# A change to a kernel

A Trainium2 kernel in raw Bass for eight cores. Each change is traced through the code before it is run; then its result is given, and at the end why.

## The inputs

From the reference program:

~~~python
kernel_name = 'mk_seq_postln_d1_jaxref_2048_4cf0e2'
def setup_inputs(seed: int = 0):
    np.random.seed(seed)
    _w = jnp.asarray
    def _L0_attn_setup():
        import jax, jax.numpy as jnp
        import numpy as np
        DIM = 2048
        H = 16
        KV = 4
        D = DIM // H
        G = H // KV
        ROPE_MAX = 2048
        def _rope_cache():
            inv_freq = 1.0 / 10000.0 ** (jnp.arange(0, D, 2, dtype=jnp.float32) / D)
            t = jnp.arange(ROPE_MAX, dtype=jnp.float32)
            freqs = jnp.einsum('i,j->ij', t, inv_freq)
            emb = jnp.concatenate([freqs, freqs], axis=-1)
            return (jnp.cos(emb)[None, None], jnp.sin(emb)[None, None])
        def _rotate_half(x):
            x1, x2 = jnp.split(x, 2, axis=-1)
            return jnp.concatenate([-x2, x1], axis=-1)
        key = jax.random.key(seed)
        ks = jax.random.split(key, 9)
        s = 0.02
        return {'x': jax.random.normal(ks[0], (2, 2048, DIM), dtype=jnp.float32), 'wq': jax.random.normal(ks[1], (DIM, DIM), dtype=jnp.float32) * s, 'bq': jax.random.normal(ks[2], (DIM,), dtype=jnp.float32) * s, 'wk': jax.random.normal(ks[3], (D * KV, DIM), dtype=jnp.float32) * s, 'bk': jax.random.normal(ks[4], (D * KV,), dtype=jnp.float32) * s, 'wv': jax.random.normal(ks[5], (D * KV, DIM), dtype=jnp.float32) * s, 'bv': jax.random.normal(ks[6], (D * KV,), dtype=jnp.float32) * s, 'wo': jax.random.normal(ks[7], (DIM, DIM), dtype=jnp.float32) * s, 'bo': jax.random.normal(ks[8], (DIM,), dtype=jnp.float32) * s}
    _L0_attn_in = _L0_attn_setup()
    def _L0_ffn_setup():
        import jax, jax.numpy as jnp
        import numpy as np
        QMAX = 127.0
        EPS = 1e-08
        def _quant_dequant(v, axis):
            scale = jnp.max(jnp.abs(v), axis=axis, keepdims=True) / QMAX
            scale = jnp.maximum(scale, EPS)
            q = jnp.clip(jnp.round(v / scale), -QMAX, QMAX)
            return q * scale
        def _ste(v, axis):
            return v + jax.lax.stop_gradient(_quant_dequant(v, axis) - v)
        key = jax.random.key(seed)
        k1, k2, k3 = jax.random.split(key, 3)
        H, I = (2048, 5632)
        x = jax.random.normal(k1, (4, 2048, H), dtype=jnp.float32)
        w_gate_up = jax.random.normal(k2, (2 * I, H), dtype=jnp.float32) * H ** (-0.5)
        w_down = jax.random.normal(k3, (H, I), dtype=jnp.float32) * I ** (-0.5)
        return {'x': x, 'w_gate_up': w_gate_up, 'w_down': w_down}
    _L0_ffn_in = _L0_ffn_setup()
    _d = {
        "L0_attn_x": _L0_attn_in["x"],
        "L0_attn_wq": _L0_attn_in["wq"],
        "L0_attn_bq": _L0_attn_in["bq"],
        "L0_attn_wk": _L0_attn_in["wk"],
        "L0_attn_bk": _L0_attn_in["bk"],
        "L0_attn_wv": _L0_attn_in["wv"],
        "L0_attn_bv": _L0_attn_in["bv"],
        "L0_attn_wo": _L0_attn_in["wo"],
        "L0_attn_bo": _L0_attn_in["bo"],
        "L0_ffn_w_gate_up": _L0_ffn_in["w_gate_up"],
        "L0_ffn_w_down": _L0_ffn_in["w_down"],
    }
    _x0 = _d["L0_attn_x"]
    _d["L0_attn_x"] = jax.random.normal(jax.random.fold_in(jax.random.key(seed), 1), (4, 4096, 2048), dtype=_x0.dtype)
    del _x0
    return _d
~~~

## The kernel

This version passes the check below. Parts that the changes do not touch are left out, as marked.

~~~python
import contextlib
import numpy as np
import ml_dtypes
import concourse.bass as bass
import concourse.mybir as mybir
from concourse.bass_utils import run_bass_kernel_spmd
F32 = mybir.dt.float32
BF16 = mybir.dt.bfloat16
F16 = mybir.dt.float16
I32 = mybir.dt.int32
AF = mybir.ActivationFunctionType
ALU = mybir.AluOpType
AX = mybir.AxisListType
# ... lines 14 to 16 left out
        self.S, self.C, self.I, self.H, self.KV, self.TG = (4096, 2048, 5632,
                                                            16, 4, 1024)
        self.T = self.S // 2
        self.D = 128
        self.NC = self.C // 128
# ... lines 22 to 24 left out
        self.NI = self.I // 128
        self.NT = self.T // 128
        self.G = self.H // self.KV
        self.NOB = self.C // 512
def host_consts(cfg):
    D, H, G, TG = cfg.D, cfg.H, cfg.G, cfg.TG
# ... lines 31 to 42 left out
    u = np.arange(TG)[None, :]
    p = np.arange(128)[:, None]
# ... lines 45 to 52 stand in the diff
    for g in range(NG):
# ... lines 54 to 59 left out
class Mem:
    def __init__(self, nc, es, cfg):
        self.nc, self.es = nc, es
        S, T, C, I, H, KV, HD, TG = (cfg.S, cfg.T, cfg.C, cfg.I, cfg.H,
                                     cfg.KV, cfg.D, cfg.TG)
        NC, NS, NG, NI, NT = cfg.NC, cfg.NS, cfg.NG, cfg.NI, cfg.NT
        KVD = KV * HD
        def dram(name, shape, dtp=F32, kind="ExternalInput"):
            return nc.dram_tensor(name, shape, dtp, kind=kind).ap()
        self.xb_d = dram("xb", [8, 4, 128, 2048])
        self.xown_d = dram("x_own", [T, C])
        self.wq_d = dram("wqb", [H, 128, 2048])
# ... lines 72 to 78 stand in the diff
        self.bv_d = dram("bv_r", [1, KVD])
        self.bo_d = dram("bo_r", [1, C])
        self.beta_d = dram("beta", [128, NG * NS])
# ... lines 82 to 88 stand in the diff
        self.x2_d = dram("x2_d", [T, C], BF16, "Internal")
        self.h_d = dram("h_d", [NT, 128, I], F32, "Internal")
        self.w2T_d = dram("w2T_d", [NC, 128, I], BF16, "Internal")
        self.rrow_d = dram("rrow_d", [2, 8, 128], F32, "Internal")
        BASE = 16512
        R2 = 65536
        CO = 131072
        R3 = CO + 4960
        def at(name, off, cols, dtp):
            return nc.alloc_sbuf_tensor_at(name, [128, cols], dtp,
                                           offset=BASE + off)
        co = [CO]
        def const(name, cols, dtp=F32, size=4):
            t = at(name, co[0], cols, dtp)
            co[0] += (cols * size + 31) // 32 * 32
            assert co[0] <= R3
            return t
# ... lines 106 to 112 stand in the diff
        self.esel = const("esel", 64, BF16, 2)
        self.bk = const("bk_s", KV)
# ... lines 115 to 123 left out
        self.qsc = const("qsc", 16)
        self.c1536 = const("c1536", 1)
# ... lines 126 to 133 left out
        self.banks = [self.pS[0][:, 0:512], self.pS[0][:, 512:1024],
                      self.pS[1][:, 0:512], self.pS[1][:, 512:1024],
                      self.pV[:, 0:512], self.pV[:, 512:1024]]
        self.pMh = [self.pM[:, 0:512], self.pM[:, 512:1024]]
# ... lines 138 to 162 left out
        self.xqT = at("xqT", R2, NC * T, BF16)
# ... lines 164 to 167 left out
                    at("ati1", R3 + 53248, 2048, BF16)]
# ... lines 169 to 180 stand in the diff
                    at("wT11", R3 + 36864, C, BF16)]]
        self.rowb = at("rowb", R3 + 20480, T, F32)
        self.hmax = at("hmax", R3 + 40960, T, F32)
        self.w2Ts = at("w2Ts", R3 + 49152, I, BF16)
        self.sg = [at(f"sgl{i}", R3 + 60416 + i * 2048, 512, F32)
                   for i in range(2)]
        self.hab = [at(f"hab{i}", R3 + 64512 + i * 2048, 512, F32)
# ... lines 188 to 205 stand in the diff
        self.slab = [at("slab0", 0, HW * 4, BF16),
# ... lines 207 to 221 left out
    def sem(self, name):
        return self.es.enter_context(self.nc.semaphore(name))
    def sems(self, name, n):
        return [self.sem(f"{name}{i}") for i in range(n)]
# ... lines 226 to 234 left out
def _program(nc, es, cfg, m):
    T, C, I, H, KV = cfg.T, cfg.C, cfg.I, cfg.H, cfg.KV
    NC, NS, NG, NMIX, NI, NT, NOB, G4 = (cfg.NC, cfg.NS, cfg.NG, cfg.NMIX,
                                         cfg.NI, cfg.NT, cfg.NOB, cfg.G)
    TG, S = cfg.TG, cfg.S
    KVD = KV * cfg.D
    NH = NG * H
    NK = NH * NS
    LAG = 3
    NST = 4 * NI
    L = NI - 1
# ... lines 246 to 249 left out
    banks, pMh = m.banks, m.pMh
# ... lines 251 to 263 left out
    w2s0 = [(NST - 24) * b // NC + 4 for b in range(NC)]
# ... lines 265 to 271 stand in the diff
            for j in range(4)]
# ... lines 273 to 275 left out
    def rbuf(r):
        return 0 if r == 1 else r % 4
    def qbuf(r):
        return 0 if r == 1 else r % 2
    def rbuf_before(r):
# ... lines 281 to 286 stand in the diff
        if level == len(levels):
            levels.append(None)
# ... lines 289 to 323 left out
    tile_done = {p: step_of[p, 3] + 1 for p in range(NI)}
    ld_st = m.sems("ld_st", 3)
    ld_const = m.sem("ld_const")
    ld_tab = m.sem("ld_tab")
    ld_wq = m.sems("ld_wq", 2)
    st_rr = m.sems("st_rr", 2)
    ld_rcp = m.sem("ld_rcp")
    st_at = m.sems("st_at", 2)
    cast_wo = m.sem("cast_wo")
    ld_wo = m.sem("ld_wo")
    ld_at = m.sems("ld_at", 2)
    ld_bo = m.sem("ld_bo")
    ld_xt = m.sems("ld_xt", 2)
    st_x2 = m.sem("st_x2")
# ... lines 338 to 343 stand in the diff
    ld_x2 = m.sems("ld_x2", 6)
    st_out = m.sems("st_out", 4)
# ... lines 346 to 351 left out
    p_s = m.sem("p_s")
# ... lines 353 to 364 stand in the diff
    a_wkv = m.sem("a_wkv")
    a_k = m.sem("a_k")
    a_exp = m.sem("a_exp")
# ... lines 368 to 375 stand in the diff
    a_abs = m.sem("a_abs")
# ... lines 377 to 394 left out
    v_pv = m.sem("v_pv")
# ... lines 396 to 400 left out
    v_yn = m.sem("v_yn")
# ... lines 402 to 418 stand in the diff
    v_hs = m.sem("v_hs")
# ... lines 420 to 436 left out
    def sync(e):
# ... lines 438 to 453 left out
        for cc in range(4):
# ... lines 455 to 462 left out
        for cc in range(4):
            stage("v", 0, cc, m.wv_d[cc])
        for cc in range(4):
            load_x(1, cc)
# ... lines 467 to 473 stand in the diff
        def inverse_sums(n):
            r8 = m.rr[0:8, (n % 2) * 128:(n % 2 + 1) * 128]
            row = m.rrow_d[n % 2]
# ... lines 477 to 479 left out
            e.dma_start(out=row, in_=r8).then_inc(st_rr[n % 2], 16)
# ... lines 481 to 516 left out
        def load_xt(tt):
            if tt >= 2:
                e.wait_ge(a_x2, tt - 1)
# ... lines 520 to 522 left out
        def load_w1(r):
            if r >= 2 * NI:
                return
            before = rbuf_before(r)
# ... lines 527 to 534 stand in the diff
            if b:
                e.wait_ge(a_w2q, b)
# ... lines 537 to 541 left out
        for tt in range(NT):
            if tt + 2 < NT:
                e.wait_ge(p_wo, 4 * (tt + 1))
                load_at(tt + 2)
            if tt == NT - 1:
                e.wait_ge(p_wo, 4 * NT)
# ... lines 548 to 553 stand in the diff
            if tt + 2 < NT:
# ... lines 555 to 559 left out
            if tt == 6:
                e.wait_ge(v_at, NH)
# ... lines 562 to 567 stand in the diff
            e.dma_start(out=m.h_d[k * 4:k * 4 + 4, :, p * 128:(p + 1) * 128]
                        .rearrange("q p t -> p q t"),
                        in_=m.hst[s % 4][:].rearrange("p (q t) -> p q t",
                                                      t=128)).then_inc(
                            st_h[s % 4], 16)
# ... lines 573 to 582 left out
        def load_h(n):
# ... lines 584 to 591 left out
            e.dma_start(out=m.hraw[n % 2][:],
                        in_=m.h_d[tt][:, hf * HW:(hf + 1) * HW]).then_inc(
                            ld_h[n % 2], 16)
# ... lines 595 to 620 stand in the diff
                load_slab(0)
            if ee == 2:
# ... lines 623 to 628 left out
            if ee == 7:
                e.wait_ge(p_gu, NST)
# ... lines 631 to 653 left out
        for n, (tg, ob, hf) in enumerate(seq):
# ... lines 655 to 680 left out
    def tensor(e):
        free = [None, None]
        def wait_free(i):
            if free[i] is not None:
                e.wait_ge(free[i][0], free[i][1])
# ... lines 686 to 730 left out
        def q_proj(n, i0, i1):
            g = n // H
            for i in range(i0, min(i1, 2 * NC)):
# ... lines 734 to 743 left out
                if c == NC - 1:
                    mm.then_inc(p_q, 1)
                    free[th] = (v_qp, 2 * n + th + 1)
# ... lines 747 to 753 stand in the diff
                     m.qpre[:, th * 512:(th + 1) * 512], start=True,
# ... lines 755 to 763 left out
        for cc in range(4):
            for kv in range(KV):
                k_mm(0, kv, range(cc * 4, cc * 4 + 4))
        for cc in range(4):
# ... lines 768 to 774 left out
        for cc in range(4):
            for kv in range(KV):
                k_mm(1, kv, range(cc * 4, cc * 4 + 4))
        for tt in range(4):
# ... lines 779 to 852 left out
        for k in range(NK):
# ... lines 854 to 873 left out
            if k >= LAG and j != LAG - 1:
# ... lines 875 to 893 stand in the diff
                e.wait_ge(v_xr, k)
            for j in range(4):
# ... lines 896 to 918 stand in the diff
            e.wait_ge(ld_at[tt % 2], 16 * (tt // 2 + 1))
            for ob in range(NOB):
# ... lines 921 to 928 left out
                i.then_inc(p_wo, 1)
                if ob == 0 and tt in (6, 10, 14):
# ... lines 931 to 961 stand in the diff
            for j in range(4):
# ... lines 963 to 967 left out
            free[0] = (v_hs, 5 * g4 + 1)
        def row(job):
# ... lines 970 to 975 stand in the diff
            i.then_inc(p_row, 1)
# ... lines 977 to 1012 stand in the diff
                    if s >= 3:
                        e.wait_ge(v_h, s - 2)
                    elif s == 0:
# ... lines 1016 to 1022 stand in the diff
                                 m.xqT[:, c * T + k * 512:
                                       c * T + (k + 1) * 512],
# ... lines 1025 to 1032 stand in the diff
                free[0] = (v_xr, 4)
# ... lines 1034 to 1037 left out
        for n, (tg, ob, hf) in enumerate(seq):
# ... lines 1039 to 1065 left out
    def vector(e):
# ... lines 1067 to 1154 left out
        for tt in range(4):
# ... lines 1156 to 1216 left out
        def rows_at(n):
# ... lines 1218 to 1221 left out
            e.tensor_tensor(m.ato[n % 2][:], m.pvraw[:], m.rcp[:],
                            ALU.mult).then_inc(v_at, 1)
        n_mask = 0
        for k in range(NK):
            n, j = divmod(k, NS)
            g, kb = n // H, order[n // H][j]
            if g * NMIX <= kb < (g + 1) * NMIX:
                off = (kb - g * NMIX) * 128
# ... lines 1230 to 1236 stand in the diff
            if n:
# ... lines 1238 to 1273 left out
        tree_last(NH - 1)
# ... lines 1275 to 1336 stand in the diff
            if k == 3:
                e.wait_ge(st_x2, 16 * NT)
            e.wait_ge(v_sx, 4 * k + 4)
            if k:
                e.wait_ge(p_xr, k)
                e.wait_ge(v_xr, k)
# ... lines 1343 to 1352 left out
        for tt in range(NT):
            y = m.xt[tt % 2]
            for ob in range(NOB):
                yb = y[:, ob * 512:(ob + 1) * 512]
                e.wait_ge(p_wo, 4 * tt + ob + 1)
                if ob == 0:
                    e.wait_ge(g_xt, tt + 1)
                e.tensor_tensor(yb, banks[ob], yb, ALU.add).then_inc(v_y, 1)
# ... lines 1361 to 1363 left out
                if ob == 0 and tt in (6, 10, 14):
# ... lines 1365 to 1381 stand in the diff
# ... lines 1382 to 1385 left out
            e.tensor_scalar(y[:], y[:], m.lnst[:, 0:1], m.lnst[:, 3:4],
                            ALU.subtract, ALU.mult).then_inc(v_yn, 1)
            e.wait_ge(v_yn, tt + 1)
            e.reduce_max(m.lnw[:, 0:1], y[:], axis=AX.X,
                         apply_absolute_value=True).then_inc(v_ym, 1)
            e.wait_ge(v_ym, tt + 1)
            e.tensor_scalar(m.sx_all[:, tt:tt + 1], m.lnw[:, 0:1],
                            1.0 / 127.0, 1e-8, ALU.mult, ALU.max).then_inc(
                                v_sx, 1)
            e.wait_ge(v_sx, tt + 1)
            if tt >= 2:
                e.wait_ge(a_q16, tt - 1)
# ... lines 1398 to 1401 left out
            if tt == 1:
# ... lines 1403 to 1414 stand in the diff
            e.wait_ge(ld_w2, 16 * (b + 1))
            e.reduce_max(m.qsc[:, 8 + part:9 + part],
                         m.w2raw[:, part * hw:(part + 1) * hw], axis=AX.X,
                         apply_absolute_value=True).then_inc(v_w2s, 1)
# ... lines 1419 to 1424 left out
            e.tensor_scalar(m.s2a[:, b:b + 1], m.qsc[:, 10:11], 1.0 / 127.0,
                            1e-8, ALU.mult, ALU.max).then_inc(v_w2s, 1)
            e.wait_ge(v_w2s, done + 4)
            if b:
# ... lines 1429 to 1443 stand in the diff
            if s >= 4:
                e.wait_ge(st_h[s % 4], 16 * (s // 4))
# ... lines 1446 to 1452 stand in the diff
# ... lines 1453 to 1455 left out
                                   ALU.mult).then_inc(v_h, 1)
        def h_max(s):
            k = steps[s][1]
            row = m.hmax[:, k * 512:(k + 1) * 512]
# ... lines 1460 to 1484 left out
        def quant_h(n):
            if n >= 2 * NT:
                return
            tt, hf = hseq[n]
# ... lines 1489 to 1492 left out
            e.tensor_tensor(hr3, hr3, bcast3(
                m.rowb[:, tt * 128:(tt + 1) * 128], HI2),
# ... lines 1495 to 1504 stand in the diff
                nn = seq.index(((tt - 5) // 4, NOB - 1, hf))
                e.wait_ge(p_y, 4 * nn + (tt - 5) % 4 + 1)
            e.tensor_scalar(m.hq[tt % 5][hf][:], hr[:], MAGIC, MAGIC,
                            ALU.add, ALU.subtract).then_inc(v_hq, 1)
        for s in range(NST):
# ... lines 1510 to 1559 stand in the diff
                inner(s - 1)
# ... lines 1561 to 1574 stand in the diff
                x_row(3, pMh[0])
            e.wait_ge(p_gu, s + 1)
            if s >= 2:
                e.wait_ge(a_silu, s - 1)
            e.tensor_tensor(m.gt[s % 2][:], pGU[s % 3][:, 0:512],
                            m.rowb[:, k * 512:(k + 1) * 512],
                            ALU.mult).then_inc(v_gt, 1)
# ... lines 1582 to 1592 left out
        for n, (tg, ob, hf) in enumerate(seq):
# ... lines 1594 to 1643 left out
    def scalar(e):
# ... lines 1645 to 1649 left out
        for cc in range(4):
            cast_w("k", cc, m.wkb)
        for cc in range(4):
# ... lines 1653 to 1662 left out
        for k in range(NK):
# ... lines 1664 to 1675 left out
            e.activation(m.pring[:, (k % 12) * TG:(k % 12 + 1) * TG],
# ... lines 1677 to 1729 stand in the diff
                             a_q16, 1)
            if tt:
# ... lines 1732 to 1745 stand in the diff
        def inner_abs(s):
# ... lines 1747 to 1749 left out
            e.activation(m.hab[s % 2][:], m.hst[s % 4][:], AF.Abs, bias=0.0,
                         scale=1.0).then_inc(a_abs, 1)
# ... lines 1752 to 1759 left out
        def row(job, dst):
            e.wait_ge(p_row, job + 1)
            e.activation(dst, pMh[1], AF.Identity, bias=0.0,
                         scale=1.0).then_inc(a_row, 1)
# ... lines 1764 to 1766 left out
        def h_row(g4):
            e.wait_ge(v_gt, NST - 7 + 2 * g4 + 1)
            row(h_job[g4], m.rowb[:, g4 * 512:(g4 + 1) * 512])
# ... lines 1770 to 1815 stand in the diff
            if s >= 2:
                e.wait_ge(v_h, s - 1)
            e.activation(m.sg[s % 2][:], m.gt[s % 2][:], AF.Silu, bias=0.0,
                         scale=m.s1a[:, 2 * p:2 * p + 1]).then_inc(a_silu, 1)
            if ee == 2:
                e.wait_ge(a_w16, 2 * NI)
# ... lines 1822 to 1825 left out
        for n, (tg, ob, hf) in enumerate(seq):
# ... lines 1827 to 1889 left out
        for tt in range(NT):
# ... lines 1891 to 1901 left out
def make_in_maps(cfg, x, wq, bq_, wk, bk_, wv, bv_, wo, bo_, w1, w2,
# ... lines 1903 to 1905 left out
    cc = np.ascontiguousarray
# ... lines 1907 to 1910 left out
    shared = dict(
        wqb=cc(f(wq).T.reshape(16, 128, cfg.H, cfg.D).transpose(2, 1, 0, 3)
# ... lines 1913 to 1920 stand in the diff
        **consts)
    in_maps = []
    for c in range(n_cores):
        b, hf = divmod(c, 2)
# ... lines 1925 to 1927 left out
        in_maps.append(dict(shared, xb=cc(xb.reshape(8, 4, 128, 2048)),
                            x_own=cc(x[b, r:r + cfg.T]),
                            beta=host_beta(cfg, hf)))
# ... lines 1931 to 1934 left out
    cfg = Cfg()
# ... lines 1936 to 1947 left out
~~~

## The check

Each version is built for the chip and then run in the instruction-level simulator with its race detector on. The run must end, and the outputs must be finite and agree with the reference within bounds. A version can fail by a data race, a semaphore race, a deadlock, NaN or inf, wrong values, a read of memory that it has not written, or a refusal by the build. The simulator fills memory that was never written with NaN and refuses most reads of bytes that still belong to an earlier tile.

## Change 1, to the kernel above

~~~diff
--- before.py
+++ after.py
@@ -45,8 +45,7 @@
     mask = np.exp((u >= p).astype(np.float64)).astype(BF)
     return dict(rts=np.ascontiguousarray(rts.reshape(D, H * D)).astype(BF),
                 mask=np.ascontiguousarray(mask),
-                ident_f=np.eye(128, dtype=np.float32),
-                ident_h=np.eye(128, dtype=np.float32).astype(np.float16))
+                ident_f=np.eye(128, dtype=np.float32))
 def host_beta(cfg, core_half):
     NG, NS, T = cfg.NG, cfg.NS, cfg.T
     beta = np.zeros((128, NG * NS), dtype=np.float32)
@@ -72,7 +71,7 @@
         self.wk_d = dram("wkb", [4, 128, 2048])
         self.wv_d = dram("wvb", [4, 128, 2048])
         self.wo_d = dram("woT", [C, C])
-        self.w1_d = dram("w1b", [2 * NI, 128, C])
+        self.w1_d = dram("w1", [2 * I, C])
         self.w2_d = dram("w2", [C, I])
         self.bq_d = dram("bqT", [128, H])
         self.bk_d = dram("bkT", [128, KV])
@@ -82,7 +81,6 @@
         self.rts_d = dram("rts", [128, H * HD], BF16)
         self.mask_d = dram("mask", [128, TG], BF16)
         self.idf_d = dram("ident_f", [128, 128])
-        self.idh_d = dram("ident_h", [128, 128], F16)
         self.out_d = dram("out", [T, C], F32, "ExternalOutput")
         self.wobf_d = dram("wobf_d", [C, C], BF16, "Internal")
         self.at_d = dram("at_d", [NG, H, 128, TG], BF16, "Internal")
@@ -106,7 +104,6 @@
         self.onesb = const("onesb", 128, BF16, 2)
         self.onesf32 = const("onesf32", 128)
         self.idf32 = const("idf32", 128)
-        self.idf16 = const("idf16", 128, F16, 2)
         self.beta = const("beta_s", NG * NS)
         self.bq = const("bq_s", H)
         self.csc = const("csc", 1)
@@ -169,12 +166,16 @@
         self.q16 = [at("q160", R3 + 63488, C, F16),
                     at("q161", R3 + 67584, C, F16)]
         self.x2b = at("x2b", R3 + 71680, C, BF16)
-        self.rows_tmp = at("rows_tmp", R3 + 18432, 512, F32)
+        self.q16i = [at("q16i0", R3 + 63488, C, BF16),
+                     at("q16i1", R3 + 67584, C, BF16)]
+        self.rows_tmp = at("rows_tmp", R3 + 57344, 512, F32)
         self.wraw = ([at("wraw0", R3, C, F32)] +
                      [at(f"wraw{i}", (i - 1) * 8192, C, F32)
                       for i in (1, 2, 3)])
         self.wq16 = [at("wqh0", R3 + 8192, C, F16),
                      at("wqh1", R3 + 28672, C, F16)]
+        self.wqi = [at("wqi0", R3 + 8192, C, BF16),
+                    at("wqi1", R3 + 28672, C, BF16)]
         self.wT = [[at("wT00", R3 + 12288, C, BF16),
                     at("wT01", R3 + 16384, C, BF16)],
                    [at("wT10", R3 + 32768, C, BF16),
@@ -188,18 +189,9 @@
                     for i in range(2)]
         self.hst = [at(f"hst{i}", R3 + 68608 + i * 2048, 512, F32)
                     for i in range(4)]
-        wmxs = [at(f"wmx{i}", 62464 + i * 512, 128, F32) for i in range(2)]
-        wsps = [at(f"wsp{i}", 63488 + i * 512, 128, F32) for i in range(2)]
-        wrows = [at(f"wrow{i}", 64512 + i * 512, 128, F32)
-                 for i in range(2)]
-        wmx_0 = at("wmx_0", R3 + 16384, 128, F32)
-        wrow_0 = at("wrow_0", R3 + 16896, 128, F32)
-        wsp_0 = at("wsp_0", R3 + 17408, 128, F32)
-        self.wmx = lambda r: wmx_0 if r < 2 else wmxs[r % 2]
-        self.wsp = lambda r: wsp_0 if r < 2 else wsps[r % 2]
-        self.wrow = lambda r: wrow_0 if r < 2 else wrows[r % 2]
         self.w2raw = at("w2raw", 24576, I, F32)
         self.w2q16 = at("w2q16", 47104, I, F16)
+        self.w2qi = at("w2qi", 47104, I, BF16)
         self.gt = [at(f"gt{i}", 58368 + i * 2048, 512, F32)
                    for i in range(2)]
         HW = I // 2
@@ -265,7 +257,8 @@
     w2_at = {}
     for b in range(NC):
         for i in range(9):
-            w2_at.setdefault(w2s0[b] + i + (i > 2), []).append((b, i))
+            w2_at.setdefault(w2s0[b] + i, []).append((b, i))
+    W2C = NI // 4 * 128
     seq = [(tg, ob, hf) for tg in range(NT // 4) for ob in range(NOB)
            for hf in range(2)]
     hseq = [(tg * 4 + j, hf) for tg in range(NT // 4) for hf in range(2)
@@ -281,6 +274,9 @@
         return {0: None, 1: 0, 2: None, 3: None, 4: 1, 5: None}.get(r, r - 4)
     def qbuf_before(r):
         return {0: None, 1: 0, 2: 1, 3: None}.get(r, r - 2)
+    def w1_rows(r):
+        row = r // 2 * 128 + r % 2 * I
+        return slice(row, row + 128)
     tree_l0, tree_add, tree_root, root_buf = {}, {}, {}, {}
     spare, levels, carry = [0, 1, 2, 3], [], None
     def settled(buf, level):
@@ -338,6 +334,9 @@
     ld_w1 = m.sems("ld_w1", 4)
     ld_w2 = m.sem("ld_w2")
     st_w2 = m.sem("st_w2")
+    tr_x = m.sems("tr_x", 2)
+    tr_w1 = m.sems("tr_w1", 2)
+    tr_w2 = m.sem("tr_w2")
     st_h = m.sems("st_h", 4)
     ld_slab = m.sems("ld_slab", 3)
     ld_h = m.sems("ld_h", 2)
@@ -353,12 +352,8 @@
     p_pv = m.sem("p_pv")
     p_sum = m.sem("p_sum")
     p_wo = m.sem("p_wo")
-    p_xT = m.sem("p_xT")
     p_xr = m.sem("p_xr")
-    p_wm = m.sem("p_wm")
-    p_wr = m.sem("p_wr")
     p_gu = m.sem("p_gu")
-    p_w2 = m.sem("p_w2")
     p_hm = m.sem("p_hm")
     p_row = m.sem("p_row")
     p_y = m.sem("p_y")
@@ -368,8 +363,6 @@
     a_sd = m.sem("a_sd")
     a_q16 = m.sem("a_q16")
     a_x2 = m.sem("a_x2")
-    a_wsp = m.sem("a_wsp")
-    a_wrow = m.sem("a_wrow")
     a_w16 = m.sem("a_w16")
     a_w2q = m.sem("a_w2q")
     a_silu = m.sem("a_silu")
@@ -402,17 +395,15 @@
     v_ym = m.sem("v_ym")
     v_sx = m.sem("v_sx")
     v_isx = m.sem("v_isx")
-    v_xT = m.sem("v_xT")
+    v_xi = m.sem("v_xi")
     v_xc = m.sem("v_xc")
     v_xr = m.sem("v_xr")
     v_wm = m.sem("v_wm")
-    v_wx = m.sem("v_wx")
     v_s1 = m.sem("v_s1")
     v_is1 = m.sem("v_is1")
-    v_wml = m.sem("v_wml")
-    v_wT = m.sem("v_wT")
+    v_wi = m.sem("v_wi")
     v_w2s = m.sem("v_w2s")
-    v_w2e = m.sem("v_w2e")
+    v_w2i = m.sem("v_w2i")
     v_gt = m.sem("v_gt")
     v_h = m.sem("v_h")
     v_hm = m.sem("v_hm")
@@ -467,7 +458,6 @@
         e.dma_start(out=m.rts[:], in_=m.rts_d).then_inc(ld_tab, 16)
         e.dma_start(out=m.mask[:], in_=m.mask_d).then_inc(ld_tab, 16)
         e.dma_start(out=m.idf32[:], in_=m.idf_d).then_inc(ld_tab, 16)
-        e.dma_start(out=m.idf16[:], in_=m.idh_d).then_inc(ld_tab, 16)
         for o in range(2, 8):
             for cc in range(4):
                 load_x(o, cc)
@@ -527,8 +517,36 @@
             if before is not None:
                 e.wait_ge(a_w16, before + 1)
             b = rbuf(r)
-            e.dma_start(out=m.wraw[b][:], in_=m.w1_d[r]).then_inc(
-                ld_w1[b], 16)
+            e.dma_start(out=m.wraw[b][:], in_=m.w1_d[w1_rows(r), :]
+                        ).then_inc(ld_w1[b], 16)
+        def turn_w1(r):
+            if r >= 2 * NI:
+                return
+            p = r // 2
+            e.wait_ge(v_wi, r + 1)
+            if p >= 2:
+                e.wait_ge(p_gu, tile_done[p - 2])
+            if r == 2:
+                e.wait_ge(a_x2, NT)
+            e.dma_start_transpose(
+                out=m.wT[p % 2][r % 2][:].rearrange("p (c o) -> p c o",
+                                                    o=128),
+                in_=m.wqi[qbuf(r)][:]).then_inc(tr_w1[r % 2], 16)
+        def turn_x(tt):
+            o = m.xqT[:, tt * 128:]
+            e.wait_ge(v_xi, tt + 1)
+            e.dma_start_transpose(
+                out=bass.AP(o.tensor, o.offset,
+                            [[o.ap[0][0], 128], [T, NC], [1, 128]]),
+                in_=m.q16i[tt % 2][:]).then_inc(tr_x[tt % 2], 16)
+        def turn_w2(b, j):
+            e.wait_ge(v_w2i, b + 1)
+            if j == 0 and b:
+                e.wait_ge(st_w2, 16 * b)
+            e.dma_start_transpose(
+                out=m.w2Ts[:, j * W2C:(j + 1) * W2C].rearrange(
+                    "p (c o) -> p c o", o=128),
+                in_=m.w2qi[:, j * W2C:(j + 1) * W2C]).then_inc(tr_w2, 16)
         def load_w2(b):
             if b >= NC:
                 return
@@ -548,6 +566,8 @@
                 for r in (2, 3, 4, 5):
                     load_w1(r)
                 load_w2(0)
+            if tt:
+                turn_x(tt - 1)
             e.wait_ge(a_x2, tt + 1)
             e.dma_start(out=m.x2_d[tt * 128:(tt + 1) * 128, :],
                         in_=m.x2b[:]).then_inc(st_x2, 16)
@@ -562,6 +582,10 @@
                 load_w1(0)
             if tt == 9:
                 load_w1(1)
+            if tt == 11:
+                turn_w1(0)
+            if tt == 15:
+                turn_w1(1)
         def store_h(s):
             p, k = steps[s]
             e.wait_ge(v_h, s + 1)
@@ -595,26 +619,36 @@
         for s in range(NST):
             p, k = steps[s]
             ee = s - (NST - 8)
-            if s == 2:
+            if s == 0:
+                turn_x(NT - 1)
                 load_w1(6)
-            elif s >= 4 and ee < 0:
+            elif s == 1:
+                turn_w1(2)
+                load_w1(7)
+            elif s == 2:
+                turn_w1(3)
+            elif s >= 4 and p < L - 1:
                 if k == 0:
                     load_w1(2 * p + 6)
+                if k == 1:
+                    turn_w1(2 * p + 2)
+                    load_w1(2 * p + 7)
                 if k == 2:
-                    load_w1(2 * p + 7)
+                    turn_w1(2 * p + 3)
+            if ee == 0:
+                turn_w1(2 * L)
+                turn_w1(2 * L + 1)
             for b, i in w2_at.get(s, ()):
                 if i == 2:
                     load_w2(b + 1)
+                if 4 <= i < 8:
+                    turn_w2(b, i - 4)
                 if i == 8:
-                    e.wait_ge(v_w2e, 6 * b + 6)
+                    e.wait_ge(tr_w2, 64 * (b + 1))
                     e.dma_start(out=m.w2T_d[b], in_=m.w2Ts[:]).then_inc(
                         st_w2, 16)
-            if s >= 2:
+            if s >= 1:
                 store_h(s - 1)
-            if s == 2:
-                load_w1(7)
-            if s == 1:
-                store_h(0)
             if ee == 0:
                 e.wait_ge(a_w16, 2 * NI)
                 e.wait_ge(st_w2, 16 * NC)
@@ -747,7 +781,7 @@
         def q_turn(n, th):
             h = n % H
             if n == 0 and th == 0:
-                e.wait_ge(ld_tab, 64)
+                e.wait_ge(ld_tab, 48)
             e.wait_ge(v_qp, 2 * n + th + 1)
             wait_free(th)
             e.matmul(pMh[th], m.rts[:, h * 128:(h + 1) * 128],
@@ -875,19 +909,6 @@
                 values(k - LAG)
         for i in range(LAG):
             values(NK - LAG + i)
-        def x_transposes(tt):
-            for hf in range(2):
-                b = hf if tt < NT - 1 else 0
-                e.wait_ge(a_q16, tt + 1)
-                wait_free(b)
-                ps = pMh[b].bitcast(F16)
-                for j in range(8):
-                    c = hf * 8 + j
-                    i = e.transpose(ps[:, j * 128:(j + 1) * 128],
-                                    m.q16[tt % 2][:, c * 128:(c + 1) * 128],
-                                    m.idf16[:])
-                i.then_inc(p_xT, 1)
-                free[b] = (v_xT, 2 * tt + hf + 1)
         def x_row(k, tmp, ps):
             e.wait_ge(v_xc, k + 1)
             if k:
@@ -896,23 +917,6 @@
                 i = e.transpose(ps[:, j * 128:(j + 1) * 128],
                                 tmp[:, j * 128:(j + 1) * 128], m.idf32[:])
             i.then_inc(p_xr, 1)
-        slot = [(v_pv, NH), banks[5]]
-        def w_max(r):
-            if r >= 2 * NI:
-                return
-            e.wait_ge(v_wm, r + 1)
-            e.wait_ge(*slot[0])
-            e.transpose(slot[1][:, 0:128], m.wmx(r)[:], m.idf32[:]).then_inc(
-                p_wm, 1)
-            slot[0] = (v_wx, r + 1)
-        def w_row(r):
-            if r >= 2 * NI:
-                return
-            e.wait_ge(a_wsp, r + 1)
-            e.wait_ge(*slot[0])
-            e.transpose(slot[1][:, 0:128], m.wsp(r)[:], m.idf32[:]).then_inc(
-                p_wr, 1)
-            slot[0] = (a_wrow, r + 1)
         e.wait_ge(ld_wo, 16)
         e.wait_ge(a_exp, NK)
         for tt in range(NT):
@@ -931,31 +935,8 @@
                     if tt == 6:
                         e.wait_ge(v_pv, NH)
                     x_row(tt // 4 - 1, m.rows_tmp, banks[4])
-                if ob == 0 and tt == 14:
-                    w_row(1)
-                if ob == 2:
-                    if tt == 8:
-                        w_max(0)
-                    if tt == 12:
-                        w_max(1)
-                    if tt == 9:
-                        w_row(0)
-            if tt:
-                x_transposes(tt - 1)
             if tt == 0:
                 sums(NH - 1)
-        slot[:] = [free[1], pMh[1]]
-        def w2_batch(b, j):
-            nb = min(8, NI - j * 8)
-            e.wait_ge(a_w2q, b + 1)
-            wait_free(0)
-            ps = pMh[0].bitcast(F16)
-            for i in range(nb):
-                c = j * 8 + i
-                t = e.transpose(ps[:, i * 128:(i + 1) * 128],
-                                m.w2q16[:, c * 128:(c + 1) * 128], m.idf16[:])
-            t.then_inc(p_w2, 1)
-            free[0] = (v_w2e, 6 * b + j + 1)
         def h_max(g4):
             wait_free(0)
             e.wait_ge(v_hm, hm_count[g4])
@@ -970,6 +951,8 @@
             e.wait_ge(a_cols, job + 1)
             if job:
                 e.wait_ge(a_row, job)
+            else:
+                wait_free(1)
             for j in range(4):
                 i = e.transpose(pMh[1][:, j * 128:(j + 1) * 128],
                                 m.rtmp[:, j * 128:(j + 1) * 128], m.idf32[:])
@@ -977,36 +960,8 @@
         for s in range(NST):
             p, k = steps[s]
             ee = s - (NST - 8)
-            if s == 2:
-                w_row(2)
-            elif s == 3:
-                w_row(4)
-            elif s >= 4 and ee < 0:
-                if k == 0:
-                    w_max(2 * p + 3)
-                if k == 1:
-                    w_row(2 * p + 3)
-                    if p == L - 2:
-                        w_max(2 * L)
-                if k == 2:
-                    if p == L - 2:
-                        w_row(2 * L)
-                        w_max(2 * L + 1)
-                    else:
-                        w_max(2 * p + 4)
-                if k == 3:
-                    w_row(2 * L + 1 if p == L - 2 else 2 * p + 4)
-            for b, i in w2_at.get(s, ()):
-                if i > 2:
-                    w2_batch(b, i - 3)
             for gu in range(2):
-                if gu and s == 1:
-                    w_max(2)
-                    w_max(3)
-                if gu and s == 2:
-                    w_row(3)
-                    w_max(4)
-                e.wait_ge(v_wT, 2 * p + gu + 1)
+                e.wait_ge(tr_w1[gu], 16 * (p + 1))
                 if gu == 0:
                     if k == 3 or s == 0:
                         e.wait_ge(v_xr, k + 1)
@@ -1016,7 +971,8 @@
                         e.wait_ge(v_y, 4 * NT)
                         e.wait_ge(v_xr, 3)
                     if p == 0:
-                        e.wait_ge(v_xT, 2 * (k * 4 + 3) + 2)
+                        e.wait_ge(tr_x[0], 32 * (k + 1))
+                        e.wait_ge(tr_x[1], 32 * (k + 1))
                 for c in range(NC):
                     i = e.matmul(pGU[s % 3][:, gu * 512:(gu + 1) * 512],
                                  m.wT[p % 2][gu][:, c * 128:(c + 1) * 128],
@@ -1025,8 +981,6 @@
                                  start=(c == 0), stop=(c == NC - 1))
                 if gu:
                     i.then_inc(p_gu, 1)
-            if s == 1:
-                x_transposes(NT - 1)
             if s == 2:
                 wait_free(0)
                 x_row(3, m.hst[3], pMh[0])
@@ -1230,7 +1184,7 @@
                 sl = m.pring[:, (k % 12) * TG + off:(k % 12 + 1) * TG]
                 e.wait_ge(a_exp, k + 1)
                 if n_mask == 0:
-                    e.wait_ge(ld_tab, 64)
+                    e.wait_ge(ld_tab, 48)
                 e.tensor_tensor(sl, sl, m.mask[:, 0:TG - off],
                                 ALU.mult).then_inc(v_mask, 1)
                 n_mask += 1
@@ -1275,62 +1229,30 @@
         def absmax(r):
             if r >= 2 * NI:
                 return
+            q = m.qsc[:, r % 4:r % 4 + 1]
             e.wait_ge(ld_w1[rbuf(r)], 16 * w1_load[r])
-            if r >= 1:
-                e.wait_ge(p_wm, 1 if r == 1 else r - 1)
-            e.reduce_max(m.wmx(r)[:],
-                         m.wraw[rbuf(r)][:].rearrange("p (i k) -> p i k",
-                                                      i=128),
-                         axis=AX.X, apply_absolute_value=True).then_inc(
-                             v_wm, 1)
-        def w_scale(r):
-            if r >= 2 * NI:
-                return
-            bank = banks[5] if r < 2 else pMh[1]
-            q = m.qsc[:, r % 4:r % 4 + 1]
-            e.wait_ge(p_wm, r + 1)
-            e.reduce_max(q, bank[:, 0:128], axis=AX.X).then_inc(v_wx, 1)
-            e.wait_ge(v_wx, r + 1)
+            e.reduce_max(q, m.wraw[rbuf(r)][:], axis=AX.X,
+                         apply_absolute_value=True).then_inc(v_wm, 1)
+            e.wait_ge(v_wm, r + 1)
             e.tensor_scalar(m.s1a[:, r:r + 1], q, 1.0 / 127.0, 1e-8,
                             ALU.mult, ALU.max).then_inc(v_s1, 1)
             e.wait_ge(v_s1, r + 1)
             if r >= 4:
-                e.wait_ge(a_wsp, r - 3)
+                e.wait_ge(a_w16, r - 3)
             e.reciprocal(m.qsc[:, 4 + r % 4:5 + r % 4],
                          m.s1a[:, r:r + 1]).then_inc(v_is1, 1)
-        def quant(r):
+        def w_int(r):
             if r >= 2 * NI:
                 return
-            x = m.wraw[rbuf(r)][:].rearrange("p (i k) -> p i k", i=128)
-            rw = m.wrow(r)[:]
-            e.wait_ge(a_wrow, r + 1)
-            e.wait_ge(v_wm, r + 1)
-            e.tensor_tensor(x, x, bass.AP(rw.tensor, rw.offset,
-                                          [[rw.ap[0][0], 128], [1, 128],
-                                           [0, NC]]),
-                            ALU.mult).then_inc(v_wml, 1)
-        def w_out(r):
-            if r >= 2 * NI:
-                return
-            p = r // 2
+            b = qbuf(r)
             e.wait_ge(a_w16, r + 1)
-            if r == 1:
-                e.wait_ge(p_xr, 3)
-                e.wait_ge(v_xr, 3)
-            if p >= 2:
-                e.wait_ge(p_gu, tile_done[p - 2])
-            e.tensor_scalar(m.wT[p % 2][r % 2][:], m.wq16[qbuf(r)][:],
-                            1536.0, None, ALU.subtract).then_inc(v_wT, 1)
-        def x_transposed(tt):
-            for hf in range(2):
-                b = hf if tt < NT - 1 else 0
-                ps = pMh[b].bitcast(F16)
-                o = m.xqT[:, hf * 8 * T + tt * 128:]
-                dst = bass.AP(o.tensor, o.offset,
-                              [[o.ap[0][0], 128], [T, 8], [1, 128]])
-                e.wait_ge(p_xT, 2 * tt + hf + 1)
-                e.tensor_scalar(dst, ps.rearrange("p (k c) -> p k c", k=8),
-                                1536.0, None, ALU.subtract).then_inc(v_xT, 1)
+            e.tensor_scalar(m.wqi[b][:], m.wq16[b][:], 1536.0, None,
+                            ALU.subtract).then_inc(v_wi, 1)
+        def x_int(tt):
+            b = tt % 2
+            e.wait_ge(a_q16, tt + 1)
+            e.tensor_scalar(m.q16i[b][:], m.q16[b][:], 1536.0, None,
+                            ALU.subtract).then_inc(v_xi, 1)
         def x_cols(k, tmp):
             if k == 0:
                 e.wait_ge(v_at, NH)
@@ -1365,17 +1287,13 @@
                     x_row(tt // 4 - 1, banks[4])
                 if ob == 0 and tt in (5, 9, 13):
                     x_cols(tt // 4 - 1, m.rows_tmp)
+                if ob == 1 and tt:
+                    x_int(tt - 1)
                 if ob == 2:
-                    if tt == 8:
-                        w_scale(0)
-                    if tt == 12:
-                        w_scale(1)
                     if tt == 10:
-                        w_out(0)
-                    if tt == 15:
-                        w_out(1)
-            if tt:
-                x_transposed(tt - 1)
+                        w_int(0)
+                    if tt == 14:
+                        w_int(1)
             e.wait_ge(v_bn, 4 * tt + 4)
             e.bn_aggr(m.lnst[:, 0:2],
                       m.bst[:, 0:24].rearrange("p (a b) -> p a b", b=6)
@@ -1403,12 +1321,8 @@
                 rows_at(NH - 1)
             if tt == 7:
                 absmax(0)
-            if tt == 9:
-                quant(0)
             if tt == 11:
                 absmax(1)
-            if tt == 14:
-                quant(1)
         def w2_scale(b, part):
             hw = I // 2
             done = 5 * b
@@ -1429,15 +1343,10 @@
                 e.wait_ge(a_w2q, b)
             e.reciprocal(m.qsc[:, 11:12], m.s2a[:, b:b + 1]).then_inc(
                 v_w2s, 1)
-        def w2_out(b, j):
-            nb = min(8, NI - j * 8)
-            ps = pMh[0].bitcast(F16)
-            e.wait_ge(p_w2, 6 * b + j + 1)
-            if j == 0 and b:
-                e.wait_ge(st_w2, 16 * b)
-            e.tensor_scalar(m.w2Ts[:, j * 1024:j * 1024 + nb * 128],
-                            ps[:, 0:nb * 128], 1536.0, None,
-                            ALU.subtract).then_inc(v_w2e, 1)
+        def w2_int(b):
+            e.wait_ge(a_w2q, b + 1)
+            e.tensor_scalar(m.w2qi[:], m.w2q16[:], 1536.0, None,
+                            ALU.subtract).then_inc(v_w2i, 1)
         def inner(s):
             p, k = steps[s]
             e.wait_ge(a_silu, s + 1)
@@ -1446,7 +1355,8 @@
                 e.wait_ge(a_abs, s - 3)
             elif s == 0:
                 e.wait_ge(st_x2, 16 * NT)
-                e.wait_ge(p_xT, 2 * NT)
+                e.wait_ge(tr_x[0], 8 * NT)
+                e.wait_ge(tr_x[1], 8 * NT)
             elif s == 3:
                 e.wait_ge(p_xr, 4)
             e.scalar_tensor_tensor(m.hst[s % 4][:],
@@ -1495,10 +1405,10 @@
                 ALU.mult).then_inc(v_hx, 1)
             e.wait_ge(v_hx, n + 1)
             if n < 4:
-                e.wait_ge(p_w2, 6 * NC)
                 e.wait_ge(st_w2, 16 * NC)
             if n == 4:
-                e.wait_ge(a_w16, 2 * NI)
+                e.wait_ge(tr_w1[0], 16 * NI)
+                e.wait_ge(tr_w1[1], 16 * NI)
             if n == 6:
                 e.wait_ge(p_gu, NST)
             if tt >= 5:
@@ -1510,50 +1420,41 @@
             p, k = steps[s]
             ee = s - (NST - 8)
             if s == 0:
-                e.wait_ge(p_wo, 4 * NT)
+                x_int(NT - 1)
                 absmax(2)
                 absmax(3)
+            elif s == 1:
+                w_int(2)
             elif s == 2:
-                quant(2)
+                w_int(3)
             elif s == 3:
-                w_out(2)
-                w_out(3)
-                absmax(5)
-            elif s >= 4 and ee < 0:
+                absmax(4)
+            elif p < L - 2:
                 if k == 0:
-                    w_scale(2 * p + 3)
-                    quant(2 * p + 2)
-                    if p == L - 2:
-                        absmax(2 * L)
+                    w_int(2 * p + 2)
+                    absmax(2 * p + 3)
                 if k == 1:
-                    if p == L - 2:
-                        w_scale(2 * L)
-                        absmax(2 * L + 1)
-                    else:
-                        absmax(2 * p + 4)
-                    w_out(2 * p + 2)
+                    w_int(2 * p + 3)
+                if k == 3:
+                    absmax(2 * p + 4)
+            elif p == L - 2:
+                if k == 0:
+                    w_int(2 * L - 2)
+                    absmax(2 * L - 1)
+                if k == 1:
+                    w_int(2 * L - 1)
+                    absmax(2 * L)
                 if k == 2:
-                    if p == L - 2:
-                        w_scale(2 * L + 1)
-                    else:
-                        w_scale(2 * p + 4)
-                    quant(2 * p + 3)
-                    if p == L - 2:
-                        quant(2 * L)
+                    absmax(2 * L + 1)
                 if k == 3:
-                    w_out(2 * p + 3)
-                    if p == L - 2:
-                        quant(2 * L + 1)
-                    else:
-                        absmax(2 * p + 5)
+                    w_int(2 * L)
             elif ee == 0:
-                w_out(2 * L)
-                w_out(2 * L + 1)
+                w_int(2 * L + 1)
             for b, i in w2_at.get(s, ()):
                 if i < 2:
                     w2_scale(b, i)
-                elif i > 2:
-                    w2_out(b, i - 3)
+                if i == 3:
+                    w2_int(b)
             if s >= 2 and ee <= 1:
                 h_max(s - 2)
             if s >= 2:
@@ -1561,14 +1462,6 @@
             if ee >= 1:
                 h_max(s - 1)
             if s == 1:
-                w_scale(2)
-                w_scale(3)
-                absmax(4)
-            if s == 2:
-                quant(3)
-                w_scale(4)
-            if s == 1:
-                x_transposed(NT - 1)
                 inner(0)
                 x_cols(3, m.hst[3])
             if s == 2:
@@ -1677,53 +1570,27 @@
                          m.pS[k % 2][:], AF.Exp,
                          bias=m.betaM[n % 2][:, kb:kb + 1],
                          scale=1.0).then_inc(a_exp, 1)
-        def w_spread(r):
-            if r >= 2 * NI:
-                return
-            i = r % 4
-            e.wait_ge(v_is1, r + 1)
-            if r >= 1:
-                e.wait_ge(p_wr, 1 if r == 1 else r - 1)
-            e.activation(m.wsp(r)[:], m.onesf32[:], AF.Identity, bias=0.0,
-                         scale=m.qsc[:, 4 + i:5 + i]).then_inc(a_wsp, 1)
-        def w_row(r):
-            if r >= 2 * NI:
-                return
-            bank = banks[5] if r < 2 else pMh[1]
-            e.wait_ge(p_wr, r + 1)
-            if r >= 1:
-                e.wait_ge(v_wml, 1 if r == 1 else r - 1)
-            e.activation(m.wrow(r)[:], bank[:, 0:128], AF.Identity, bias=0.0,
-                         scale=1.0).then_inc(a_wrow, 1)
         def quant(r):
             if r >= 2 * NI:
                 return
-            e.wait_ge(v_wml, r + 1)
+            e.wait_ge(v_is1, r + 1)
             before = qbuf_before(r)
             if before is not None:
-                e.wait_ge(v_wT, before + 1)
-            e.activation(m.wq16[qbuf(r)][:].rearrange("p (k i) -> p k i",
-                                                      i=128),
-                         m.wraw[rbuf(r)][:].rearrange("p (i k) -> p k i",
-                                                      i=128),
-                         AF.Identity, bias=m.c1536[:], scale=1.0).then_inc(
+                e.wait_ge(tr_w1[before % 2], 16 * (before // 2 + 1))
+            elif r == 3:
+                e.wait_ge(a_x2, NT)
+            e.activation(m.wq16[qbuf(r)][:], m.wraw[rbuf(r)][:], AF.Identity,
+                         bias=m.c1536[:],
+                         scale=m.qsc[:, 4 + r % 4:5 + r % 4]).then_inc(
                              a_w16, 1)
         for tt in range(NT):
-            if tt == 8:
-                w_spread(0)
-            if tt == 9:
-                w_row(0)
-            if tt == 12:
-                w_spread(1)
-            if tt == 14:
-                w_row(1)
             y = m.xt[tt % 2]
             e.wait_ge(v_ag, tt + 1)
             e.activation(m.lnst[:, 2:3], m.lnst[:, 1:2], AF.Sqrt,
                          bias=m.ceps[:], scale=1.0).then_inc(a_sd, 1)
             e.wait_ge(v_isx, tt + 1)
             if tt >= 2:
-                e.wait_ge(p_xT, 2 * (tt - 1))
+                e.wait_ge(tr_x[tt % 2], 16 * (tt // 2))
             e.activation(m.q16[tt % 2][:], y[:], AF.Identity,
                          bias=m.c1536[:],
                          scale=m.lnw[:, 1 + tt % 2:2 + tt % 2]).then_inc(
@@ -1732,14 +1599,14 @@
                 e.wait_ge(st_x2, 16 * tt)
             e.activation(m.x2b[:], y[:], AF.Identity, bias=0.0,
                          scale=1.0).then_inc(a_x2, 1)
-            if tt == 9:
+            if tt == 8:
                 quant(0)
-            if tt == 14:
+            if tt == 12:
                 quant(1)
         def w2_quant(b):
             e.wait_ge(v_w2s, 5 * b + 5)
             if b:
-                e.wait_ge(p_w2, 6 * b)
+                e.wait_ge(tr_w2, 64 * b)
             e.activation(m.w2q16[:], m.w2raw[:], AF.Identity,
                          bias=m.c1536[:], scale=m.qsc[:, 11:12]).then_inc(
                              a_w2q, 1)
@@ -1770,46 +1637,24 @@
         for s in range(NST):
             p, k = steps[s]
             ee = s - (NST - 8)
-            if s == 2:
-                w_row(2)
+            if s == 0:
                 quant(2)
-            elif s == 3:
-                w_row(4)
-            elif s >= 4 and ee < 0:
+                quant(3)
+            elif s >= 4 and p < L - 1:
                 if k == 0:
-                    w_spread(2 * p + 3)
-                    quant(2 * p + 2)
-                if k == 1:
-                    w_row(2 * p + 3)
-                    if p == L - 2:
-                        w_spread(2 * L)
-                if k == 2:
-                    if p == L - 2:
-                        w_row(2 * L)
-                        w_spread(2 * L + 1)
-                    else:
-                        w_spread(2 * p + 4)
                     quant(2 * p + 3)
-                    if p == L - 2:
+                if p == L - 2:
+                    if k == 1:
                         quant(2 * L)
-                if k == 3:
-                    if p == L - 2:
-                        w_row(2 * L + 1)
+                    if k == 2:
                         quant(2 * L + 1)
-                    else:
-                        w_row(2 * p + 4)
+            if s >= 3 and k == 3 and p < L - 2:
+                quant(2 * p + 4)
             for b, i in w2_at.get(s, ()):
                 if i == 2:
                     w2_quant(b)
             if s >= 2:
                 inner_abs(s - 1)
-            if s == 1:
-                w_spread(2)
-                w_spread(3)
-            if s == 2:
-                w_row(3)
-                quant(3)
-                w_spread(4)
             if s == 1:
                 inner_abs(0)
             e.wait_ge(v_gt, s + 1)
@@ -1913,8 +1758,7 @@
                .reshape(cfg.H, 128, 2048)),
         wkb=chunks(f(wk)), wvb=chunks(f(wv)),
         woT=cc(f(wo).T), w2=cc(f(w2)),
-        w1b=cc(f(w1).reshape(2, cfg.NI, 128, 16, 128)
-               .transpose(1, 0, 4, 2, 3).reshape(2 * cfg.NI, 128, cfg.C)),
+        w1=cc(f(w1)),
         bqT=cc(f(bq_).reshape(cfg.H, cfg.D).T),
         bkT=cc(f(bk_).reshape(cfg.KV, cfg.D).T),
         bv_r=cc(f(bv_).reshape(1, -1)), bo_r=cc(f(bo_).reshape(1, -1)),
~~~

### Trace

1. The hunks, in diff order.
- host_consts and `idh_d`/`idf16`: the F16 identity goes; constants shrink by 256 bytes.
- `w1_d`: plain `[2I, C]` instead of a blocked layout; `w1_rows(r)` picks the 128 rows.
- Mem: BF16 aliases `q16i`, `wqi`, `w2qi` over `q16`, `wq16`, `w2q16`; `rows_tmp` moves from R3+18432 to R3+57344; wmx/wsp/wrow go.
- `w2_at` loses its gap after i=2; `W2C` is new.
- Semaphores `tr_x[2]`, `tr_w1[2]`, `tr_w2`, `v_xi`, `v_wi`, `v_w2i` arrive; p_xT, p_wm, p_wr, p_w2, a_wsp, a_wrow, v_xT, v_wx, v_wml, v_wT, v_w2e go.
- sync: `turn_x`, `turn_w1`, `turn_w2` (DMA transposes), and a new step schedule.
- tensor: all F16 transposes go; waits on tr_*; ld_tab 64 becomes 48.
- vector: `absmax` now includes scale and reciprocal; `w_int`, `x_int`, `w2_int` subtract 1536 in place.
- scalar: `quant` takes its scale from `qsc`; a new schedule.

2. Constants. ld_tab now has rts, mask and ident_f, 3×16 = 48, matching both printed waits. NI = 44, so W2C = 11·128 = 1408 and 4·1408 = 5632 = I. w2s0 runs 4, 13, 23, ..., 146, with gaps of at least 9; i = 0..8 fits without overlap.

3. Scale layout. Rows of w1 now lie on partitions, so the row maximum over the free axis is directly a [128,1] scale. `s1a[:, 2*p:2*p+1]` in Silu is per output row, the same quantity. The F16 result near 1536 has spacing 1, so it rounds to integers, and BF16 holds those up to 127 exactly. The transpose puts element (o, c·128+k) at partition k, column c·128+o, as the matmul slice `wT[..][:, c*128:(c+1)*128]` expects. For x, steps `[T, NC], [1, 128]` at column tt·128 give c·T + t, matching the matmul's read.

4. Legality of the transposes. The Trainium skill's DMA page asks for HWDGE, an SBUF destination, 2-byte data, partitions a multiple of 16 and 32-byte alignment. All are issued by sync, are BF16 and span 128 partitions. BASE 16512, R3 = 136032 and every offset are multiples of 32. It also warns that two transposing streams corrupt each other; only sync's queue issues printed transposes, so there is one stream. Whether the builder takes a 3-D `out` with a 2-D `in` does not show in the code.

5. In-place subtraction. F16 in and BF16 out have the same address and width. Does a split-port mode spoil it? Each element is written exactly where it was read, with no shift, so no other element's source is lost.

6. w1, first tiles. qbuf is 0,0,0,1,0,1 for r = 0..5. The scalar does quant(0) at tt=8, after vector's absmax(0) at the end of tt=7, itself after the load in sync's tt=6. w_int(0) is at vector tt=10 and turn_w1(0) at sync tt=11. quant(1) at scalar tt=12 waits `tr_w1[0]` ≥ 16 and v_is1 ≥ 2 (vector end of tt=11); its load at sync tt=9 waited a_w16 ≥ 1. w_int(1) is at vector tt=14, turn_w1(1) at sync tt=15. load_w1(4) at sync tt=15 needs a_w16 ≥ 2, given at scalar tt=12. No cycle.
quant(2) at s=0 waits tr_w1[1] ≥ 16. quant(3) writes wq16[1] and waits a_x2 ≥ NT; turn_w1(2) also waits that. turn_w1(2) at sync s=1 follows w_int(2) at vector s=1; turn_w1(3) follows w_int(3), both s=2.

7. w1, middle. The `steps` definition is left out; ordinary steps are taken as s = 4p+k. At p=1: w_int(4) at s=4 needs a_w16 ≥ 5, from scalar s=3, whose v_is1 ≥ 5 comes from absmax(4) at s=3 and whose tr_w1[0] ≥ 32 from sync s=1. quant(5) at s=4 needs tr_w1[1] ≥ 32, from sync s=2. turn_w1(4) at s=5 waits p_gu ≥ 4, so tile 0's reads of wT[0] are finished. PE at p=2 (s=8) needs 48 on each: turns 4 and 5 at s=5 and s=6. load_w1(8) at s=4 waits a_w16 ≥ 5; load_w1(9) at s=5 waits 6, from s=4. All are satisfied by earlier or same-step work that does not wait on sync's later work.

8. w1, end. L = 43. At p=41: quant(85) at s=164, quant(86) at s=165 waits tr_w1[0] ≥ 16·43, that is turn 84 at sync s=165, needing v_wi ≥ 85 (vector s=164) and p_gu ≥ 164. Could sync be stuck before it? Its store_h(163) at s=164 waits v_h 164, done by vector's inner(163) in s=164, which needs only Silu 163. quant(87) at s=166 waits turn 85, at sync s=166, fed by w_int(85) in vector s=165. w_int(86) is at s=167 and w_int(87) at ee=0; sync's ee=0 turns 86 and 87, the former after p_gu ≥ 168. load_slab(0) over wraw1..3 waits a_w16 ≥ 88. The counter reaches 16·44 on each tr_w1, matching quant_h's new `16 * NI`.

9. x path. x_int(tt-1) at vector tt, ob=1 waits a_q16 ≥ tt; turn_x(tt-1) is at sync tt. q16(tt) waits `tr_x[tt % 2]` ≥ 16·(tt//2): tt=2 needs tt=0's, tt=15 needs seven odd turns, the last issued at sync tt=14. turn_x(15) at s=0 follows x_int(15) in vector s=0. PE for k waits 32(k+1) per parity, two tiles each; k=3 gives 128.
Does turn_x(0) overwrite attention data under xqT sooner than before? x_int(0) sits behind p_wo ≥ 6, and `sums(NH - 1)` is in PE's tt=0, ahead of it; the Trainium skill says matmuls complete in program order. Other occupants of that range are left out.

10. Aliases with the last q16 buffers. q16[0] is 63488..67584 and q16[1] 67584..71680 above R3. sg[1] at 62464..64512 overlaps q16i[0], still read by turn_x(14). Is Silu 1 ordered after it? Silu 1 waits v_gt ≥ 2; vector's gt of s=1 comes after inner(0) in that step, and inner(0) now waits `tr_x[0]` and `tr_x[1]` ≥ 8·16 = 128. hab and hst follow from the same waits. Closed.

11. rows_tmp. Its new 57344..59392 lies past ati1 (ends 57344), and inside w2Ts (49152..60416). w2Ts is first written at s=8 by turn_w2(0,0), behind v_w2i from a vector that had passed x_row(2). wT01 no longer has rows_tmp under it, so dropping the p_xr wait there is sound. Earlier occupants of that hole are partly in lines left out, so it stays a residual risk.

12. w2 path. w2_scale at s=4 and 5, w2_quant at s=6, w2_int at s=7, turns at s=8..11, store at s=12 after tr_w2 ≥ 64. Four transposes share the semaphore, but every wait is for a full multiple of 64, and batch b+1's quant waits 64(b+1) before anything can increment again; a partial mixture cannot satisfy it. `st_w2` guards w2Ts at j=0. quant_h's `st_w2` wait implies tr_w2.
Semaphore sharing on tr_w1[1]: turn 3 follows quant(3), which sits after quant(2)'s wait for turn 1. Closed.

13. PE banks. pMh[0] keeps wait_free(0) before x_row(3) and h_max; pMh[1]'s first row job gains `wait_free(1)`, standing for the removed slot. No printed line uses a removed semaphore.

14. Weighing. No fault was found. The riskiest new access is Silu's write of sg[1] against turn_x(14)'s read, closed by inner(0)'s `e.wait_ge(tr_x[0], 8 * NT)`. What remains is the builder's acceptance of the 3-D transpose and unseen occupants under rows_tmp. The forecast is a pass.

Verdict before the run: it passes the check (chance of passing: 77 in 100).

### Result

The version passed the check. It also gave the right result on a Trainium2 chip.

## Why change 1 passed

A near version failed with a semaphore race:

~~~text
SemaphoreRace: Activation (I-32655) waits for semaphore $126 tr_x >= 16, which can be met by SP (I-527) (incremented it to 16) and also by SP (I-539) (incremented it to 32): on hardware the wait may pass after either.
~~~

From that version to this one:

~~~diff
--- before.py
+++ after.py
@@ -335,5 +335,5 @@
     ld_w2 = m.sem("ld_w2")
     st_w2 = m.sem("st_w2")
-    tr_x = m.sem("tr_x")
+    tr_x = m.sems("tr_x", 2)
     tr_w1 = m.sems("tr_w1", 2)
     tr_w2 = m.sem("tr_w2")
@@ -539,5 +539,5 @@
                 out=bass.AP(o.tensor, o.offset,
                             [[o.ap[0][0], 128], [T, NC], [1, 128]]),
-                in_=m.q16i[tt % 2][:]).then_inc(tr_x, 16)
+                in_=m.q16i[tt % 2][:]).then_inc(tr_x[tt % 2], 16)
         def turn_w2(b, j):
             e.wait_ge(v_w2i, b + 1)
@@ -972,5 +972,6 @@
                         e.wait_ge(v_xr, 3)
                     if p == 0:
-                        e.wait_ge(tr_x, 16 * (k * 4 + 4))
+                        e.wait_ge(tr_x[0], 32 * (k + 1))
+                        e.wait_ge(tr_x[1], 32 * (k + 1))
                 for c in range(NC):
                     i = e.matmul(pGU[s % 3][:, gu * 512:(gu + 1) * 512],
@@ -1355,5 +1356,6 @@
             elif s == 0:
                 e.wait_ge(st_x2, 16 * NT)
-                e.wait_ge(tr_x, 16 * NT)
+                e.wait_ge(tr_x[0], 8 * NT)
+                e.wait_ge(tr_x[1], 8 * NT)
             elif s == 3:
                 e.wait_ge(p_xr, 4)
@@ -1589,5 +1591,5 @@
             e.wait_ge(v_isx, tt + 1)
             if tt >= 2:
-                e.wait_ge(tr_x, 16 * (tt - 1))
+                e.wait_ge(tr_x[tt % 2], 16 * (tt // 2))
             e.activation(m.q16[tt % 2][:], y[:], AF.Identity,
                          bias=m.c1536[:],
~~~

The tightest place is the reuse of `q16[tt % 2]`: the scalar at tt=2 must not rewrite buffer 0 until `turn_x(0)` has read it.

In the near version all x transposes raised one `tr_x`. The only wait inside `turn_x(1)` is `v_xi` ≥ 2, which comes after `a_q16` ≥ 2, given at scalar tt=1. So it can be in flight beside `turn_x(0)` before the scalar's tt=2 wait for `16 * (tt - 1)` = 16. The message shows this: the Activation wait for 16 can be met by two SP instructions, those that raise `tr_x` to 16 and to 32, which are the transposes of tiles 0 and 1. The Trainium skill's DMA page states the rule: two DMAs in flight on one semaphore can fill a count before the first has landed.

`.then_inc(tr_x[tt % 2], 16)` separates them. On `tr_x[0]` the next increment is `turn_x(2)`. It waits `v_xi` ≥ 3, hence `a_q16` ≥ 3, which the scalar gives only after its own wait `e.wait_ge(tr_x[tt % 2], 16 * (tt // 2))`. So each parity has one transpose in flight. The PE's `32 * (k + 1)` on both semaphores counts two tiles per parity for each k, and `8 * NT` = 128 covers eight. The near version was not run on a chip.

The trace in hindsight. The pass was forecast, but the deciding risk was not argued. Step 9 counted the `tr_x` waits correctly (tt=2 needs one even turn, tt=15 seven odd ones, k=3 gives 128). It did not ask whether a later transpose could meet the same wait. Step 12 asked that question only of `tr_w2` and `tr_w1`. Step 14 ranked the `sg[1]` alias as riskiest, while the near version's failure lay in the `tr_x` count.

Step 8's "needs only Silu 163" says too much: `inner(163)` also waits on `st_h` and `a_abs`, both met by work of earlier steps. The result settles step 4's doubt on the builder's acceptance of the 3-D `out`, and step 11's on `rows_tmp` as far as the simulator and this chip run show. Steps 7 and 9 rested on left-out lines: the `steps` definition and the other occupants under xqT.

To carry over. When double-buffered DMA transposes signal completion, check for each wait that every increment it does not count is ordered after that wait or after the increments it counts; here one semaphore per buffer gives that and a shared one does not.
